# Transformer layer: causal sliding-window attention, then a ternary feed-forward projection

A Trainium2 kernel in raw Bass, and a series of changes to it. Each change is traced through the code, then its result is given.

Five engine queues run side by side and are ordered only by counting semaphores. After layer norm and the QKV projections, a loop of 128 steps (16 heads times 8 tile pairs) has the tensor engine write scores into banks 0 to 3, and the vector engine merges the window tiles and takes negated row maxima into `neg_max`. Every fourth step `maxima_to_rows` transposes eight tiles' maxima into spare columns of bank 2, the vector engine copies them to `max_rows`, and a DMA places them as an extra row of `q_stack` opposite a row of ones in `k_stack`. Ten steps behind, `scores_t` writes transposed and already shifted scores into banks 4 and 5, where the scalar engine applies the exponential, and GPSIMD masks the result. Twelve steps behind, `times_v` accumulates outputs and row sums in banks 6 and 7, which later feed the division, the output projection and the quantised feed-forward product.

## The inputs

The reference program's inputs, by name, type and shape:

~~~text
L0_attn_hidden_states: float32 [1, 2048, 512]
L0_attn_Wqkv: float32 [512, 1536]
L0_attn_q_norm_w: float32 [512]
L0_attn_k_norm_w: float32 [512]
L0_attn_Wo: float32 [512, 512]
L0_ffn_weight: float32 [512, 512]
L0_ffn_rram_variation: float32 [512, 512]
~~~

## The kernel

This version passes the check below. Parts that the changes do not touch are left out, as marked.

~~~python
from contextlib import ExitStack
import numpy as np
import concourse.bass as bass
from concourse import mybir
F32 = mybir.dt.float32
F32R = mybir.dt.float32r
BF16 = mybir.dt.bfloat16
U32 = mybir.dt.uint32
ALU = mybir.AluOpType
ACT = mybir.ActivationFunctionType
AX_X = mybir.AxisListType.X
P = 128
SEQ, DIM = 2048, 512
HEADS, HEAD_DIM = 16, 32
HALF = HEAD_DIM // 2
WINDOW = 256
TILES = SEQ // P
CHUNKS = DIM // P
GROUP = 512
GT = GROUP // P
GROUPS = SEQ // GROUP
PAIRS = TILES // 2
STEPS = HEADS * PAIRS
STACKED = 3 * HEAD_DIM
NSTACK = 3
ST_LAG = 10
PV_LAG = 11
NPT = 5
LN_EPS, RMS_EPS, THETA = 1e-5, 1e-6, 10000.0
SCALE = 1.0 / float(np.sqrt(HEAD_DIM))
TH_X, SC_X, TH_W, SC_W = 0.33, 0.5, 0.2, 0.6
LOWEST = -3.0e38
def build(nc, x_d, wqkv_d, qkw_d, wo_d, wf_d, rram_d, cos_d, sin_d, ident_d, out_d):
    ctx = ExitStack()
    with ctx:
        def sb(name, shape, dt=F32):
            return ctx.enter_context(nc.sbuf_tensor(name, shape, dt))
        def steps(name):
            return ctx.enter_context(nc.semaphore(name))
        sum_scr = nc.dram_tensor("sum_scr", [2, HEADS, SEQ // 2], F32, kind="Internal").ap()
        rec_scr = nc.dram_tensor("rec_scr", [2, HEADS, SEQ // 2], F32, kind="Internal").ap()
        qk_scr = nc.dram_tensor("qk_scr", [2, HEADS, 3, HEAD_DIM, SEQ], F32, kind="Internal").ap()
        ones_scr = nc.dram_tensor("ones_scr", [1, SEQ], F32, kind="Internal").ap()
# ... lines 44 to 102 left out
        psum = ctx.enter_context(nc.psum_tensor("psum", [P, 8, 512], F32))
        BANK_XT, BANK_SUMS, BANK_PAIR, BANK_RMS = 0, 1, 2, 6
        BANK_ST, BANK_O = 4, 6
        BANK_WO, BANK_XQ, BANK_FFN = 0, 7, 5
        NWO = 5
# ... lines 108 to 146 left out
        def f32(ap):
            return ap.bitcast(F32)
        x_tiles = x_d.rearrange("(t p) n -> t p n", p=P)
        out_tiles = out_d.rearrange("(t p) n -> t p n", p=P)
        def pair_free(engine, n):
            if n < 2:
                return
            g, p = divmod(n - 2, 6)
            if p < 4:
                engine.wait_ge(roped, 4 * (4 * g + p) + 4)
                engine.wait_ge(squared, 8 * g + 2 * p + 2)
            else:
                engine.wait_ge(v_out, 4 * g + 2 * (p - 4) + 2)
        def qk_raw(p):
            if p < 2:
                return region_o[:, 1024 * p:1024 * (p + 1)].rearrange("p (k n) -> p k n", k=CHUNKS)
            return normed[:, 2 * p - 4:2 * p - 2, :].rearrange("p i (a n) -> p (i a) n", a=2)
        def w_halves(p):
            for half in range(2):
                yield (qk_raw(p).rearrange(
                           "c k (h x f) -> c x k h f", x=2, f=HALF)[:, half],
                       lambda s, half=half: wqk[:, s, :, 256 * p + P * half:256 * p + P * (half + 1)].rearrange(
                           "c k (h f) -> c k h f", f=HALF))
        def xt_bank(t):
            return (BANK_XT, BANK_RMS, BANK_RMS + 1, BANK_SUMS)[t] if t < GT else BANK_XT
        def high_buffer(n):
            return half_h[:, n % 4, :] if n < 8 * GROUPS - 4 else last_h[:, n % 4, :]
        def low_buffer(n):
            return normed[:, n % 4, :].bitcast(F32R) if n < 8 * GROUPS - 4 else last_n[:, n % 4, :].bitcast(F32R)
        def buffer_free(engine, n):
            if n < 8 * GROUPS - 4:
                if n // 4 - 1 >= 0:
                    engine.wait_ge(a_half[n % 4], 48 * (n // 4))
        def low_wait(engine, n):
            if n in LOW_DVE:
                engine.wait_ge(k_low, LOW_DVE.index(n) + 1)
            else:
                engine.wait_ge(q_low, n - sum(m < n for m in LOW_DVE) + 1)
        def half_from(h):
            return SEQ - GROUP if h == 0 else SEQ // 2
        def head_pair(n):
            return divmod(n, PAIRS)
        LOW_DVE = [8 * GROUPS - i for i in (8, 7, 4, 3)]
        M_TR = {4 * c + 5: c for c in range(2 * HEADS)}
        TERN = [36, 52, 68, 84]
        TERN_OPS = {t + 2 * i: (k, i) for k, t in enumerate(TERN) for i in range(4)}
        W_TR = {TERN[i // 2] + 8 + 6 * (i % 2): i for i in range(8)}
        STAGED = {4 * c + 5 + PV_LAG + 3 * (c == 0): c for c in range(2 * HEADS)}
        after = {2 * c + half: 32 * c + 29 + PV_LAG + 6 * half for c in range(CHUNKS) for half in range(2)}
        LOAD_SUMS = {n + 3 - u % 2: u for u, n in after.items()}
        RECIP = {n + 5 - u % 2: u for u, n in after.items()}
        STORE_RECS = {n + 6 - u % 2: u for u, n in after.items()}
        SPREAD = {n + 8 - u % 2: u for u, n in after.items()}
        DIVIDE = {n + 11 - u % 2 + 2 * q: 2 * u + q for u, n in after.items() for q in range(2)}
        EARLY_O = [STEPS - 3, STEPS + 1, STEPS + 5]
        SPLIT_O = [(0, 0), (0, 1), (0, 2), (1, 0), (1, 1), (1, 2), (0, 3), (1, 3)] + [
            (g, c) for g in (2, 3) for c in range(CHUNKS)]
        BY_DVE = (0, CHUNKS - 1)
        LATE_STORES = {6: 2, 12: 3, 18: 6, 22: 7}
        LAST = STEPS + 32
        WO_S = [16, 20, 24, 28]
        block = ctx.enter_context(nc.Block())
        @block.sync
        def _(eng):
            def load_x(g):
                for i in range(GT):
                    eng.dma_start(x_in[:, i, :], x_tiles[GT * g + i]).then_inc(a_x, 16)
            def load_wo(k):
                if k >= 2:
                    eng.wait_ge(wo_low, k - 1)
                eng.dma_start(stage_w[:, k % 2, 0:DIM], wo_d[P * k:P * (k + 1), :]).then_inc(a_wraw[k % 2], 16)
            def load_trig(g):
                cols = slice(GROUP * g, GROUP * (g + 1))
                eng.dma_start(trig[:, g % 2, 0, :], cos_d[:, cols]).then_inc(a_trig[g % 2], 16)
                eng.dma_start(trig[:, g % 2, 1, :], sin_d[:, cols]).then_inc(a_trig[g % 2], 16)
            def store_half(g, c):
                n = 8 * g + c
                qk, hg, half = c // 4, (c // 2) % 2, c % 2
                for s in range(3):
# ... lines 226 to 231 left out
                    stored = a_half if n < 8 * GROUPS - 4 else a_last
                    eng.dma_start(dst, f32(high_buffer(n) if high else low_buffer(n))).then_inc(stored[n % 4], 16)
            load_x(0)
            eng.dma_start(ident[:, :], ident_d).then_inc(a_const, 16)
# ... lines 236 to 242 left out
            eng.wait_ge(const_set, 4)
            eng.dma_start(ones_scr.rearrange("r (b t) -> (r b) t", t=P), ones[0:TILES, :]).then_inc(a_one, 16)
            eng.wait_ge(xhat, GT)
            load_x(1)
# ... lines 247 to 264 left out
            def prepare_stack(i):
                eng.wait_ge(a_one, 16)
                if i < 2:
                    eng.wait_ge(qk_mm, 8 * GROUPS)
                else:
                    eng.wait_ge(v_mm, TILES)
                eng.dma_start(f32(k_stack[i][STACKED:STACKED + 1, :]), ones_scr).then_inc(a_ones[i], 16)
            def load_stack(h, half):
                i = h % NSTACK
                cols = slice(half_from(h), SEQ) if half else slice(0, half_from(h))
                if h >= NSTACK:
                    eng.wait_ge(st, TILES * (h - NSTACK) + TILES // 2 * (half + 1))
                for qk, stack in ((0, q_stack), (1, k_stack)):
                    eng.dma_start(f32(stack[i][0:STACKED, cols]),
                                                        qk_scr[qk, h].rearrange("s d t -> (s d) t")[:, cols]).then_inc(a_stack[i][half], 16)
# ... lines 280 to 291 left out
            def load_x3(t):
                if t >= 4:
                    eng.wait_ge(x1_s, t - 3)
                eng.dma_start(x3[:, t % 4, :], x_tiles[t]).then_inc(a_x3[t % 4], 16)
            for s in range(LAST):
                if s in M_TR:
                    c = M_TR[s]
                    h, half = divmod(c, 2)
                    eng.wait_ge(m_row, c + 1)
                    dst = q_stack[h % NSTACK][STACKED:STACKED + 1, 1024 * half:1024 * (half + 1)]
                    eng.dma_start(f32(dst), f32(max_rows[:, c % 2, :])).then_inc(a_rows[c % 2], 16)
                if s == 6:
                    load_stack(1, 1)
# ... lines 305 to 356 left out
                if s in (STEPS + PV_LAG + 2, STEPS + PV_LAG + 4):
                    eng.wait_ge(expd, 2 * STEPS)
                    eng.wait_ge(selected, 2 * STEPS - HEADS)
                    eng.wait_ge(pv, STEPS // 2)
# ... lines 361 to 381 left out
            for i in range(4):
                eng.wait_ge(a_out[i], 16 * (TILES // 4))
        @block.tensor
        def _(eng):
            SPLIT = ((0, 0), (0, 1), (1, 0))
            def transpose_x(t):
                eng.wait_ge(xhat, t + 1)
                if t >= GT:
                    eng.wait_ge(xt_high, t)
                    eng.wait_ge(xt_low, t)
                for k in range(CHUNKS):
                    last = nc.tensor.transpose(psum[:, xt_bank(t), P * k:P * (k + 1)],
                                               x_hat[:, t % 2, P * k:P * (k + 1)], ident[:, :])
                last.then_inc(xtr, 1)
            def project_qk(g, p):
                n = 6 * g + p
                pair_free(eng, n)
                for half in range(2):
# ... lines 400 to 402 left out
                    for k in range(CHUNKS):
                        for a, b in SPLIT:
                            w = wqk[:, a, k, 256 * p + P * half:256 * p + P * (half + 1)]
                            last = nc.tensor.matmul(psum[:, BANK_PAIR + 2 * (n % 2) + half, :], w,
                                                    x_t[g % 2][:, b, k, :], start=(k == 0 and a + b == 0),
                                                    stop=(k == CHUNKS - 1 and a == 1))
                    last.then_inc(qk_mm, 1)
            def project_v(g, p, e):
# ... lines 411 to 416 left out
                for k in range(CHUNKS):
                    for a, b in SPLIT:
                        last = nc.tensor.matmul(psum[:, BANK_PAIR + 2 * (n % 2) + e, :],
                                                x_t[g % 2][:, b, k, P * i:P * (i + 1)],
                                                wv[:, a, k, :], start=(j == 0), stop=(j == 11))
                        j += 1
                last.then_inc(v_mm, 1)
            def sum_squares(g, s):
                eng.wait_ge(sq_added, 6 * g + 3 * s + 3)
                if 2 * g + s - 1 >= 0:
                    eng.wait_ge(r_dev, 2 * g + s)
                for i in range(GT):
                    last = nc.tensor.matmul(psum[:, BANK_SUMS, i:i + 1], sqsum[:, s, P * i:P * (i + 1)],
                                            ones[:, 0:1], start=True, stop=True)
                last.then_inc(sq_mm, 1)
            def spread_rms(g, s):
                eng.wait_ge(diag_s, GT * (2 * g + s) + GT)
                if g:
                    eng.wait_ge(scaled, 8 * (g - 1) + 4 * s + 4)
                nc.tensor.matmul(psum[:, BANK_RMS + s, :], ones[:, :], diag[:, s, :],
                                             start=True, stop=True).then_inc(rms_mm, 1)
            eng.wait_ge(a_const, 16)
# ... lines 439 to 441 left out
            for g in range(GROUPS):
# ... lines 443 to 454 left out
                for e in range(2):
                    project_v(g, 1, e)
                    if e == (1 if g + 1 < GROUPS else 0):
                        spread_rms(g, 1)
            def scores(n):
# ... lines 460 to 466 left out
                if n >= 2:
                    eng.wait_ge(maxed, n - 1)
                elif n == 0:
                    eng.wait_ge(r_dev, 2 * GROUPS)
                    eng.wait_ge(xt_low, TILES)
                else:
                    eng.wait_ge(v_out, TILES - 2)
                qs, ks = q_stack[h % NSTACK], k_stack[h % NSTACK]
                for e in range(2):
                    qt = 2 * j + e
                    k0 = max(0, qt - 2)
                    last = nc.tensor.matmul(psum[:, 2 * (n % 2) + e, P * (k0 - qt + 2):3 * P],
                                            qs[0:STACKED, P * qt:P * (qt + 1)],
                                            ks[0:STACKED, P * k0:P * (qt + 1)], start=True, stop=True)
                last.then_inc(score, 1)
            def maxima_to_rows(c, s):
                h, half = divmod(c, 2)
                eng.wait_ge(maxed, 4 * c + 4)
                nc.tensor.transpose(psum[0:PAIRS, 2 * (s % 2), 3 * P:4 * P],
                                    f32(neg_max[:, h % 2, PAIRS * half:PAIRS * (half + 1)]), ident[:, :]).then_inc(m_tr, 1)
            def transpose_w(i):
                k, d0 = divmod(i, 2)
                eng.wait_ge(w_tern, 4 * k + 4)
                return k, 2 * d0
            def scores_t(n):
                h, j = head_pair(n)
                c = 2 * h + min(2 * j + 3, TILES - 1) // PAIRS
                eng.wait_ge(a_rows[c % 2], 16 * (c // 2 + 1))
                if n == 0:
                    eng.wait_ge(v_out, TILES)
                qs, ks = q_stack[h % NSTACK], k_stack[h % NSTACK]
                for e in range(2):
                    kt = 2 * j + e
                    if 2 * (n - 1) + e >= 0:
                        eng.wait_ge(expd, 2 * (n - 1) + e + 1)
                    q1 = min(TILES, kt + 3)
                    last = nc.tensor.matmul(psum[:, BANK_ST + e, 0:P * (q1 - kt)],
                                            ks[0:STACKED + 1, P * kt:P * (kt + 1)],
                                            qs[0:STACKED + 1, P * kt:P * q1], start=True, stop=True)
                    last.then_inc(st, 1)
            def products_of(jj):
                if jj == 0:
                    return [(0, 0, 1, True, True), (0, 1, 1, True, False), (1, 1, 1, False, True)]
                return [(2 * jj - 1, 2 * jj, 2, True, False), (2 * jj - 2, 2 * jj, 1, False, False),
                        (2 * jj + 1, 2 * jj + 1, 1, False, False), (2 * jj, 2 * jj, 2, False, True)]
            def times_v(n, part):
                h, j = head_pair(n)
                c = n // 4
                eng.wait_ge(selected, (2 * PAIRS - 1) * h + min(2 * (j - 1 + part) + 1, 2 * PAIRS - 2) + 1)
                if n % 4 == 1 and part == 0:
                    if c - 2 >= 0:
                        eng.wait_ge(staged, c - 1)
                    if n == 1:
                        eng.wait_ge(scaled, 8 * GROUPS)
                first = 2 * P * (n // 2 % 2)
                lanes = [products_of(j - 1), products_of(j)]
                for i in (2 * part, 2 * part + 1):
                    for lane in range(2):
                        if i >= len(lanes[lane]):
                            continue
                        kt, q0, width, start, stop = lanes[lane][i]
                        probs = prob[:, (n - j + kt // 2) % NPT, kt % 2, P * (q0 - kt):P * (q0 - kt + width)]
                        at = first + P * (q0 - 2 * (j - 1 + lane))
                        for r, w in ((2 * lane, v[:, kt, HEAD_DIM * h:HEAD_DIM * (h + 1)]),
                                     (2 * lane + 1, ones[:, 0:HEAD_DIM])):
                            last = nc.tensor.matmul(psum[32 * r:32 * r + 32, BANK_O + c % 2, at:at + P * width], w,
                                                    probs, start=start, stop=stop, tile_position=(0, 32 * r))
                if part:
                    last.then_inc(pv, 1)
            for s in range(STEPS + PV_LAG + 1):
                n = s - PV_LAG
                if n % 2 and 0 <= s - ST_LAG < STEPS:
                    scores_t(s - ST_LAG)
                if s < STEPS:
                    scores(s)
                else:
                    if s - 2 < STEPS:
                        eng.wait_ge(maxed, s - 1)
                if s in M_TR:
                    maxima_to_rows(M_TR[s], s)
                if s in W_TR:
                    k, d0 = transpose_w(W_TR[s])
                    for e in range(2):
                        last = nc.tensor.transpose(psum[:, 2 * (s % 2) + e, 3 * P:4 * P],
                                                   w_fold[:, k % 2, P * (d0 + e):P * (d0 + e + 1)], ident[:, :])
                    last.then_inc(w_tr, 1)
                if n % 2 == 0 and 0 <= s - ST_LAG < STEPS:
                    scores_t(s - ST_LAG)
                if n > 0 and n % 2 == 0:
                    for part in range(2):
                        times_v(n - 1, part)
            def project_o(t, chunks):
                g, i = divmod(t, GT)
                if chunks[0] == 0:
                    if t >= NWO:
                        eng.wait_ge(x1_s, t - NWO + 1)
                    elif t == 0:
                        eng.wait_ge(wo_high, CHUNKS)
                        eng.wait_ge(wo_low, CHUNKS)
                        eng.wait_ge(maxed, STEPS)
                        eng.wait_ge(expd, 2 * STEPS)
                for c in chunks:
                    n = SPLIT_O.index((g, c))
                    eng.wait_ge(o_high, n + 1)
                    if (g, c) == BY_DVE:
                        eng.wait_ge(o_low_dve, 1)
                    else:
                        eng.wait_ge(o_low, n - (n > SPLIT_O.index(BY_DVE)) + 1)
                    for a, b in SPLIT:
                        last = nc.tensor.matmul(psum[:, BANK_WO + t % NWO, :],
                                                o_split[g % 2][:, a, c, P * i:P * (i + 1)], wo[:, b, c, :],
                                                start=(c == 0 and a + b == 0), stop=(c == CHUNKS - 1 and a == 1))
                if chunks[-1] == CHUNKS - 1:
                    last.then_inc(wo_mm, 1)
            def transpose_xq(t):
# ... lines 582 to 586 left out
                for c in range(CHUNKS):
                    last = nc.tensor.transpose(psum[:, BANK_XQ, 0:DIM // 2].bitcast(BF16)[:, P * c:P * (c + 1)],
                                               xq[:, t % 6, P * c:P * (c + 1)], ident_bf[:, :])
                last.then_inc(xq_tr, 1)
            def ffn(t):
# ... lines 592 to 594 left out
                if t >= 2:
                    eng.wait_ge(out_s, t - 1)
                else:
                    eng.wait_ge(expd, 2 * STEPS)
                j = 0
                for c in range(CHUNKS):
                    for a in range(2):
                        last = nc.tensor.matmul(psum[:, BANK_FFN + t % 2, :], xq_t[t % 2][:, c, :], wf[:, a, c, :],
                                                start=(j == 0), stop=(j == 7))
                        j += 1
                last.then_inc(ffn_mm, 1)
            eng.wait_ge(m_row, 2 * HEADS)
            for t in range(NWO):
                project_o(t, range(CHUNKS - 1))
            for t in range(TILES + 6):
                if t < TILES:
                    project_o(t, range(CHUNKS - 1 if t < NWO else 0, CHUNKS))
                if 0 <= t - 5 < TILES:
                    transpose_xq(t - 5)
                if 0 <= t - 6 < TILES:
                    ffn(t - 6)
        @block.scalar
        def _(eng):
            eng.wait_ge(const_set, 4)
            def ln_sqrt(g):
                eng.wait_ge(aggr, GT * g + 4)
                if g - 1 >= 0:
                    eng.wait_ge(ln_rstd, g)
                nc.scalar.activation(dev[:, :], mean_var[:, :, 1], ACT.Sqrt, bias=ln_bias[:, 0:1]).then_inc(ln_dev, 1)
            def high_x(t):
                eng.wait_ge(xtr, t + 1)
                g, i = divmod(t, GT)
                if g >= 2:
                    eng.wait_ge(v_mm, GT * (g - 2) + 4)
                nc.scalar.copy(x_t[g % 2][:, 0, :, P * i:P * (i + 1)],
                                            psum[:, xt_bank(t), :].rearrange("p (k t) -> p k t", k=CHUNKS)).then_inc(xt_high, 1)
            def squares(g, p):
                for half in range(2):
# ... lines 633 to 635 left out
                    if m >= 0:
                        eng.wait_ge(sq_added, (3 * (m // 2) + (0 if m % 2 == 0 else 2)) + 1)
                    nc.scalar.activation(square[:, half, :],
                                                      psum[:, BANK_PAIR + 2 * ((6 * g + p) % 2) + half, :],
                                                      ACT.Square).then_inc(squared, 1)
            def rms_sqrt(g, s):
                m = 2 * g + s
                eng.wait_ge(sq_mm, m + 1)
                if g:
                    eng.wait_ge(r_rec, m - 1)
                nc.scalar.activation(rms_dev[:, s, :], psum[:, BANK_SUMS, 0:GT], ACT.Sqrt,
                                                bias=ln_bias[:, 1:2], scale=1.0 / DIM).then_inc(r_dev, 1)
            def evacuate_v(g, p, e):
                t = GT * g + 2 * p + e
                eng.wait_ge(v_mm, t + 1)
                nc.scalar.copy(v[:, t, :], psum[:, BANK_PAIR + 2 * ((6 * g + 4 + p) % 2) + e, :]).then_inc(v_out, 1)
            def high_qk(g, c):
                n = 8 * g + c
                eng.wait_ge(scaled, n + 1)
                buffer_free(eng, n)
                nc.scalar.copy(high_buffer(n), f32(low_buffer(n))).then_inc(q_high, 1)
            ln_sqrt(0)
            def high_w(p):
                eng.wait_ge(a_wqk[p], 16)
                for raw, kept in w_halves(p):
                    nc.scalar.copy(kept(0), raw).then_inc(w_high, 1)
            high_w(0)
            for t in range(GT):
                high_x(t)
            high_w(1)
            for g in range(GROUPS):
                if g + 1 < GROUPS:
                    ln_sqrt(g + 1)
                for p in range(4):
# ... lines 670 to 672 left out
                    if g + 1 < GROUPS:
                        high_x(GT * (g + 1) + p)
                    if p < 2 and g:
                        high_qk(g - 1, 4 + 2 * p)
                        high_qk(g - 1, 5 + 2 * p)
                    if p < 2 and g == 0:
                        high_w(2 + p)
                    if p == 2 and g == 0:
                        eng.wait_ge(a_wv, 16)
                        for k in range(CHUNKS):
                            nc.scalar.copy(wv[:, 0, k, :], v_raw[:, k, :]).then_inc(wv_high, 1)
                for e in range(2):
                    evacuate_v(g, 0, e)
# ... lines 686 to 688 left out
                for e in range(2):
                    evacuate_v(g, 1, e)
                    if g + 1 == GROUPS:
                        high_qk(g, 4 + 2 * e)
                        high_qk(g, 5 + 2 * e)
            nc.scalar.activation(exp_ready[:, :], ln_bias[:, 0:1], ACT.Exp)
            def exponentials(n):
                h, j = head_pair(n)
                if (n - NPT + 1) // 2 >= 0:
                    eng.wait_ge(pv, (n - NPT + 1) // 2 + 1)
                if n == 0:
                    eng.wait_ge(xtr, TILES)
                    eng.wait_ge(roped, 16 * GROUPS)
                for e in range(2):
                    eng.wait_ge(st, 2 * n + e + 1)
                    cols = P * min(3, TILES - 2 * j - e)
                    nc.scalar.activation(prob[:, n % NPT, e, 0:cols], psum[:, BANK_ST + e, 0:cols],
                                                   ACT.Exp, scale=SCALE).then_inc(expd, 1)
            def stage(c):
                eng.wait_ge(pv, 2 * c + 2)
                if c >= 2:
                    eng.wait_ge(a_stage[c % 2], 48 * (c // 2))
                if c == 0:
                    for i in range(2, 4):
                        eng.wait_ge(a_half[i], 48 * (2 * GROUPS - 1))
                nc.scalar.copy(o_stage[:, c % 2, :], psum[:, BANK_O + c % 2, :]).then_inc(staged, 1)
            def high_o(g, chunks):
                for c in chunks:
                    eng.wait_ge(o_done, GROUPS * c + g + 1)
                    if g < 2 and c == 0:
                        eng.wait_ge(st, TILES * (HEADS - 2 + g))
                    if g >= 2:
                        eng.wait_ge(wo_mm, GT * (g - 2) + 4)
                    nc.scalar.copy(o_split[g % 2][:, 0, c, :], o_t[:, c, GROUP * g:GROUP * (g + 1)]).then_inc(o_high, 1)
            for s in range(STEPS + PV_LAG + 3):
                at_end = s >= STEPS
                if s in STAGED and at_end:
                    stage(STAGED[s])
                if 0 <= s - ST_LAG < STEPS:
                    exponentials(s - ST_LAG)
                if s in STAGED and not at_end:
                    stage(STAGED[s])
                if s in EARLY_O:
                    high_o(0, [EARLY_O.index(s)])
                if s in WO_S:
                    k = WO_S.index(s)
                    eng.wait_ge(a_wraw[k % 2], 16 * (k // 2 + 1))
                    eng.wait_ge(a_last[k], 48)
                    nc.scalar.copy(wo[:, 0, k, :], stage_w[:, k % 2, 0:DIM]).then_inc(wo_high, 1)
            high_o(1, range(CHUNKS - 1))
            high_o(0, [CHUNKS - 1])
            high_o(1, [CHUNKS - 1])
            copies = {u + 3 if u < 5 else u + 5: u for u in range(TILES)}
            splits = {1: (2, range(CHUNKS - 1)), 5: (2, [CHUNKS - 1]), 8: (3, range(CHUNKS))}
            for t in range(TILES + 5):
                if t in copies:
                    u = copies[t]
                    eng.wait_ge(xq_tr, u + 1)
                    if u - 2 >= 0:
                        eng.wait_ge(ffn_mm, u - 1)
                    nc.scalar.copy(
                        xq_t[u % 2][:, :, :],
                        psum[:, BANK_XQ, 0:DIM // 2].bitcast(BF16).rearrange("p (c t) -> p c t", c=CHUNKS)).then_inc(xq_out, 1)
                if t in splits:
                    high_o(*splits[t])
                if t < TILES:
                    eng.wait_ge(aggr3, t + 1)
                    if t - 4 >= 0:
# ... lines 757 to 760 left out
        def _(eng):
# ... lines 762 to 769 left out
            def rotate(g, p):
                m = 4 * g + p
                u = 4 * (p // 2) + 2 * (p % 2)
                if g:
                    eng.wait_ge(scaled, 8 * (g - 1) + 2 * p + 2)
                eng.wait_ge(roped, 4 * m + 2)
                nc.gpsimd.tensor_tensor(unit[:, u, :], rope[:, 0, :], rope[:, 1, :], ALU.subtract).then_inc(rotated, 1)
                eng.wait_ge(roped, 4 * m + 4)
                nc.gpsimd.tensor_tensor(unit[:, u + 1, :], rope[:, 2, :], rope[:, 3, :], ALU.add).then_inc(rotated, 1)
            def add_squares(g, p):
                s = p // 2
                eng.wait_ge(squared, 8 * g + 2 * p + 2)
                if p % 2 == 0:
                    if g:
                        eng.wait_ge(sq_mm, 2 * (g - 1) + s + 1)
                    nc.gpsimd.tensor_tensor(sqsum[:, s, :], square[:, 0, :], square[:, 1, :], ALU.add).then_inc(sq_added, 1)
                else:
                    for half in range(2):
                        n = 6 * g + 3 * s + 1 + half
# ... lines 789 to 791 left out
            def low_qk(g, c):
                n = 8 * g + c
                if n not in LOW_DVE:
                    eng.wait_ge(q_high, n + 1)
                    nc.gpsimd.tensor_tensor(low_buffer(n), f32(low_buffer(n)), f32(high_buffer(n)),
                                                       ALU.subtract).then_inc(q_low, 1)
            for g in range(GROUPS):
                for p in range(4):
                    add_squares(g, p)
                    rotate(g, p)
                    if p < 2 and g:
                        low_qk(g - 1, 4 + 2 * p)
                        low_qk(g - 1, 5 + 2 * p)
# ... lines 805 to 808 left out
            def low_o(g, c):
                eng.wait_ge(o_high, SPLIT_O.index((g, c)) + 1)
                nc.gpsimd.tensor_tensor(o_split[g % 2][:, 1, c, :], o_t[:, c, GROUP * g:GROUP * (g + 1)],
                                                   f32(o_split[g % 2][:, 0, c, :]), ALU.subtract).then_inc(o_low, 1)
            for n in range(STEPS):
                if n + ST_LAG - 2 in EARLY_O:
                    low_o(0, EARLY_O.index(n + ST_LAG - 2))
                h, j = head_pair(n)
                eng.wait_ge(expd, 2 * n + 2)
                near = prob[:, n % NPT, :, 0:P]
                nc.gpsimd.affine_select(out=near, in_=near, compare_op=ALU.is_ge, fill=0.0, base=0,
                                                      pattern=[[0, 2], [1, P]], channel_multiplier=-1).then_inc(selected, 1)
                if j < PAIRS - 1:
                    far = prob[:, n % NPT, :, 2 * P:3 * P]
                    nc.gpsimd.affine_select(out=far, in_=far, compare_op=ALU.is_ge, fill=0.0,
# ... lines 824 to 838 left out
        def _(eng):
            vec = nc.vector
            def ln_stats(g):
                for i in range(GT):
                    eng.wait_ge(a_x, 64 * (g + 1))
                    if GT * (g - 1) + i >= 0:
                        eng.wait_ge(xhat, GT * (g - 1) + i + 1)
                    vec.bn_stats(stats[:, i, :], x_in[:, i, :]).then_inc(bn, 1)
                for i in range(GT):
                    eng.wait_ge(bn, GT * g + i + 1)
                    vec.bn_aggr(mean_var[:, i, :], stats[:, i, :]).then_inc(aggr, 1)
            def ln_recip(g):
                eng.wait_ge(ln_dev, g + 1)
                vec.reciprocal(rstd[:, :], dev[:, :]).then_inc(ln_rstd, 1)
            def normalise(t):
                g, i = divmod(t, GT)
                eng.wait_ge(ln_rstd, g + 1)
                if t - 2 >= 0:
                    eng.wait_ge(xtr, t - 1)
                vec.tensor_scalar(x_hat[:, t % 2, :], x_in[:, i, :], mean_var[:, i, 0:1],
                                            rstd[:, i:i + 1], ALU.subtract, ALU.mult).then_inc(xhat, 1)
            def low_x(t):
                g, i = divmod(t, GT)
                eng.wait_ge(xt_high, t + 1)
                vec.tensor_tensor(x_t[g % 2][:, 1, :, P * i:P * (i + 1)],
                                              psum[:, xt_bank(t), :].rearrange("p (k t) -> p k t", k=CHUNKS),
                                              f32(x_t[g % 2][:, 0, :, P * i:P * (i + 1)]), ALU.subtract).then_inc(xt_low, 1)
# ... lines 866 to 887 left out
            def scale_qk(g, c):
                n, s = 8 * g + c, c // 4
                eng.wait_ge(rms_mm, 2 * g + s + 1)
                eng.wait_ge(rotated, n + 1)
                buffer_free(eng, n)
                vec.tensor_tensor(f32(low_buffer(n)), unit[:, c, :], psum[:, BANK_RMS + s, :],
                                              ALU.mult).then_inc(scaled, 1)
            def low_qk(chunks):
                for n in chunks:
                    eng.wait_ge(q_high, n + 1)
                    vec.tensor_tensor(low_buffer(n), f32(low_buffer(n)), f32(high_buffer(n)),
                                                 ALU.subtract).then_inc(k_low, 1)
            def low_w(k):
                for i, (raw, kept) in enumerate(w_halves(k)):
                    eng.wait_ge(w_high, 2 * k + i + 1)
                    vec.tensor_tensor(kept(1), raw, f32(kept(0)), ALU.subtract).then_inc(w_low, 1)
# ... lines 904 to 915 left out
            for g in range(GROUPS):
# ... lines 917 to 923 left out
                for p in range(4):
                    rope_products(g, p)
                    if more:
                        low_x(t + p)
                        if p < 2:
                            normalise(t + 2 + p)
                    if p < 2 and g:
                        scale_qk(g - 1, 4 + 2 * p)
                        scale_qk(g - 1, 5 + 2 * p)
                    if p < 2 and g == 0:
                        low_w(2 + p)
                    if p == 2 and g == 0:
                        for k in range(CHUNKS):
                            eng.wait_ge(wv_high, k + 1)
                            vec.tensor_tensor(wv[:, 1, k, :], v_raw[:, k, :], f32(wv[:, 0, k, :]),
                                                          ALU.subtract).then_inc(wv_low, 1)
                    if p == 2:
                        rms_recip(g, 0)
                for c in range(4):
                    scale_qk(g, c)
                if not more:
                    low_qk(LOW_DVE[:2])
                rms_recip(g, 1)
            def fill(h):
                if h == 0:
                    eng.wait_ge(r_dev, 2 * GROUPS)
                else:
                    eng.wait_ge(maxed, PAIRS * h - 1)
                vec.memset(psum[:, 0:2, 0:P], LOWEST).then_inc(filled, 1)
            def merge(n):
                eng.wait_ge(score, n + 1)
                if n in M_TR:
                    eng.wait_ge(m_tr, M_TR[n] + 1)
                if n in W_TR:
                    eng.wait_ge(w_tr, W_TR[n] + 1)
                vec.copy_predicated(psum[:, 2 * (n % 2):2 * (n % 2) + 2, 0:P], mask[:, :, :].bitcast(U32),
                                                psum[:, 2 * (n % 2):2 * (n % 2) + 2, 2 * P:3 * P]).then_inc(merged, 1)
            def maximum(n):
                h, j = head_pair(n)
                slot = 2 * (n % 2)
                eng.wait_ge(merged, n + 1)
                if h >= 2 and j % 4 == 0:
                    eng.wait_ge(m_tr, 2 * (h - 2) + j // 4 + 1)
                if j == 0:
                    vec.tensor_reduce(neg_max[:, h % 2, 0:1], psum[:, slot, 0:P], axis=AX_X, op=ALU.max, negate=True)
                    vec.tensor_reduce(neg_max[:, h % 2, 1:2], psum[:, slot + 1, 0:2 * P], axis=AX_X,
                                                 op=ALU.max, negate=True).then_inc(maxed, 1)
                else:
                    vec.tensor_reduce(neg_max[:, h % 2, 2 * j:2 * j + 2], psum[:, slot:slot + 2, 0:2 * P],
                                                 axis=AX_X, op=ALU.max, negate=True).then_inc(maxed, 1)
            def evacuate_rows(c, s):
                eng.wait_ge(m_tr, c + 1)
                if c >= 2:
                    eng.wait_ge(a_rows[c % 2], 16 * (c // 2))
                vec.tensor_copy(max_rows[:, c % 2, :], psum[0:PAIRS, 2 * (s % 2), 3 * P:4 * P]).then_inc(m_row, 1)
            def ternary_w(k, i):
                w, var, fold = stage_w[:, k % 2, 0:DIM], stage_w[:, k % 2, DIM:2 * DIM], w_fold[:, k % 2, :]
                if i == 0:
                    eng.wait_ge(a_wraw2[k % 2], 32 * (k // 2 + 1))
                    if k >= 2:
                        eng.wait_ge(w_tr, 2 * (k - 2) + 2)
                if 4 * k + i - 1 >= 0:
                    eng.wait_ge(w_tern, 4 * k + i)
                if i == 0:
                    vec.tensor_scalar(fold, w, TH_W, SC_W, ALU.is_gt, ALU.mult).then_inc(w_tern, 1)
                elif i == 1:
                    vec.tensor_scalar(w, w, -TH_W, SC_W, ALU.is_lt, ALU.mult).then_inc(w_tern, 1)
                elif i == 2:
                    vec.tensor_tensor(fold, fold, w, ALU.subtract).then_inc(w_tern, 1)
                else:
                    vec.tensor_tensor(fold, fold, var, ALU.add).then_inc(w_tern, 1)
            def split_wf(i, s):
                k, d0 = i // 2, 2 * (i % 2)
                eng.wait_ge(w_tr, i + 1)
                for e in range(2):
                    src = psum[:, 2 * (s % 2) + e, 3 * P:4 * P]
                    high = wf[:, 0, d0 + e, P * k:P * (k + 1)]
                    vec.tensor_scalar(high, src, SC_X, None, ALU.mult).then_inc(wf_high, 1)
                    eng.wait_ge(wf_high, 2 * i + e + 1)
                    vec.scalar_tensor_tensor(wf[:, 1, d0 + e, P * k:P * (k + 1)], src, SC_X, f32(high),
                                                         ALU.mult, ALU.subtract).then_inc(wf_low, 1)
            def recip_sums(u):
                eng.wait_ge(a_sums[u % 2], 16 * (u // 2 + 1))
                if u - 2 >= 0:
                    eng.wait_ge(a_recs[u % 2], 16 * (u // 2))
                vec.reciprocal(recs[:, u % 2, :], sums[:, u % 2, :]).then_inc(recd, 1)
            def divide(i):
                c, g = divmod(i, GROUPS)
                cols = slice(GROUP * g, GROUP * (g + 1))
                eng.wait_ge(a_bc[i // 2 % 2], 64 * (i // 4 + 1))
                vec.tensor_tensor(o_t[:, c, cols], o_t[:, c, cols], rec_bc[:, cols], ALU.mult).then_inc(o_done, 1)
            def finish_projections(s):
                for c in ((4, 5), (6, 7))[s]:
                    scale_qk(GROUPS - 1, c)
                if s == 0:
                    low_qk(LOW_DVE[2:])
            late = GROUPS * CHUNKS - 2
            eng.wait_ge(mask_set, 1)
            fill(0)
            finish_projections(0)
            for s in range(LAST):
                if s < STEPS:
                    merge(s)
                if s in M_TR:
                    evacuate_rows(M_TR[s], s)
                if s in W_TR:
                    split_wf(W_TR[s], s)
                if s < STEPS:
                    maximum(s)
                    if s % PAIRS == PAIRS - 2 and s // PAIRS + 1 < HEADS:
                        fill(s // PAIRS + 1)
                if s in WO_S:
                    k = WO_S.index(s)
                    eng.wait_ge(wo_high, k + 1)
                    vec.tensor_tensor(wo[:, 1, k, :], stage_w[:, k % 2, 0:DIM], f32(wo[:, 0, k, :]),
                                                  ALU.subtract).then_inc(wo_low, 1)
                if s in TERN_OPS:
                    ternary_w(*TERN_OPS[s])
                if s in RECIP:
                    recip_sums(RECIP[s])
                if s in DIVIDE and DIVIDE[s] < late:
                    divide(DIVIDE[s])
                    if DIVIDE[s] == late - 1:
# ... lines 1047 to 1079 left out
            def result(t):
                eng.wait_ge(ffn_mm, t + 1)
                if t >= 4:
                    eng.wait_ge(a_out[t % 4], 16 * (t // 4))
                vec.tensor_tensor(out_stage[:, t % 4, :], psum[:, BANK_FFN + t % 2, :], x1[:, t % 8, :],
                                             ALU.add).then_inc(out_s, 1)
            for t in range(TILES + 6):
                if t < TILES:
                    residual(t)
                if 0 <= t - 1 < TILES:
                    quantise(t - 1)
                if 0 <= t - 6 < TILES:
                    result(t - 6)
def kernel(L0_attn_hidden_states, L0_attn_Wqkv, L0_attn_q_norm_w, L0_attn_k_norm_w, L0_attn_Wo, L0_ffn_weight,
# ... lines 1094 to 1099 left out
    cos = np.tile(np.cos(angle).astype(f4), (P // HALF, 1))
    sin = np.tile(np.sin(angle).astype(f4), (P // HALF, 1))
    def by_chunk(w):
        return np.asarray(w).reshape(2, 8, 2, HALF).transpose(1, 3, 0, 2).reshape(P, CHUNKS)
# ... lines 1104 to 1113 left out
    args = [nc.dram_tensor(f"in_{n}", a.shape, mybir.dt.from_np(a.dtype), kind="ExternalInput").ap()
            for n, a in arrays.items()]
    out = nc.dram_tensor("out", (SEQ, DIM), F32, kind="ExternalOutput").ap()
# ... lines 1117 to 1120 left out
~~~

## The check

Each version is built for the chip and then run in the instruction-level simulator with its race detector on. The run must end, and the outputs must be finite and agree with the reference within bounds. A version can fail by a data race (a PSUM bank conflict among them), a semaphore race, a deadlock, NaN or inf, wrong values, a read of memory that it has not written, or a refusal by the build. The simulator fills memory that was never written with NaN and refuses most reads of bytes that still belong to an earlier tile.

## Change 1, to the kernel above

~~~diff
--- before.py
+++ after.py
@@ -952,8 +952,6 @@
                 vec.memset(psum[:, 0:2, 0:P], LOWEST).then_inc(filled, 1)
             def merge(n):
                 eng.wait_ge(score, n + 1)
-                if n in M_TR:
-                    eng.wait_ge(m_tr, M_TR[n] + 1)
                 if n in W_TR:
                     eng.wait_ge(w_tr, W_TR[n] + 1)
                 vec.copy_predicated(psum[:, 2 * (n % 2):2 * (n % 2) + 2, 0:P], mask[:, :, :].bitcast(U32),
~~~

The change removes from `merge` the wait on `m_tr` at the steps listed in `M_TR`. Two things are to be checked: whether the transpose in `maxima_to_rows` is still ordered against the `copy_predicated` that accesses the same `psum` bank, and whether `evacuate_rows` still reads `psum` only after that transpose has completed.

The first step in `M_TR` is 5, with `c` = 0. On the tensor queue `scores(5)` raises `score` to 6, and then `maxima_to_rows(0, 5)` writes bank 2, partitions 0 to 7, behind `eng.wait_ge(maxed, 4 * c + 4)`, that is 4. On the vector queue `merge(5)` waits for `score` at 6; the steps of `W_TR` are all even, so no other wait applies. Its `copy_predicated` reads and writes banks 2 and 3 on all 128 partitions.

`score` 6 is signalled by a matmul in front of the transpose, and `maxed` 4 comes from `maximum(3)`. Neither puts the transpose before or after `copy_predicated`. The columns differ, `3 * P:4 * P` against `0:P` and `2 * P:3 * P`, but the Trainium skill's page "PSUM — Partial Sum Buffer" counts any two engines in one bank and quadrant at the same time as a collision.

`evacuate_rows(0, 5)` opens with `eng.wait_ge(m_tr, c + 1)`, so its read does follow the transpose. It stands behind `merge(5)` on the vector queue, so that wait does nothing for `copy_predicated`. The two accesses of bank 2 race.

Verdict: it fails with a data race.

Result: the version failed with a data race.

~~~text
PsumBankConflict: PSUM bank conflict (core 0): DVE READ(psum) and the earlier PE WRITE(psum) both use PSUM bank 2, partitions 0-31, and nothing orders them: the earlier instruction is PE instruction #693 and engine DVE is only synchronized with PE instructions through #692. Two engines may not access one 2048-byte PSUM bank within the same 32-partition quadrant at the same time, reads included and whether or not their bytes overlap (here partitions 0-7 on PE and 0-127 on DVE): the bank is one single-ported RAM per partition and the hardware does not arbitrate. On trn2 the NEFF runs to completion and NRT reports TRAINIUM_NC_ERROR_TYPE_PSUM_COLLISION (NRT_EXEC_COMPLETED_WITH_ERR, code 1004), a colliding read can return corrupted data and a colliding Activation or DVE write is mostly dropped; measured for every pairing of a PE write, an Activation read or write and a DVE read or write in one block, clean across quadrants and across banks. Order the two with a semaphore wait, or put them on different banks. (neuron-cc's scheduler fences such pairs, in a pass concourse does not run; Tile serializes the accesses to each PSUM bank.)
[cut]
~~~

## Change 2, to the kernel above

~~~diff
--- before.py
+++ after.py
@@ -482,7 +482,13 @@
             def maxima_to_rows(c, s):
                 h, half = divmod(c, 2)
                 eng.wait_ge(maxed, 4 * c + 4)
-                nc.tensor.transpose(psum[0:PAIRS, 2 * (s % 2), 3 * P:4 * P],
+                if s <= ST_LAG:
+                    eng.wait_ge(v_out, TILES)
+                    if c:
+                        eng.wait_ge(m_row, c)
+                else:
+                    eng.wait_ge(expd, 2 * (s - ST_LAG))
+                nc.tensor.transpose(psum[0:PAIRS, BANK_ST + 1, 3 * P:4 * P],
                                     f32(neg_max[:, h % 2, PAIRS * half:PAIRS * (half + 1)]), ident[:, :]).then_inc(m_tr, 1)
             def transpose_w(i):
                 k, d0 = divmod(i, 2)
@@ -500,6 +506,12 @@
                     if 2 * (n - 1) + e >= 0:
                         eng.wait_ge(expd, 2 * (n - 1) + e + 1)
                     q1 = min(TILES, kt + 3)
+                    if e and n == 0:
+                        eng.wait_ge(m_row, 2)
+                    if e and n - 1 + ST_LAG in M_TR:
+                        eng.wait_ge(m_row, M_TR[n - 1 + ST_LAG] + 1)
+                    if e and n + ST_LAG in M_TR:
+                        maxima_to_rows(M_TR[n + ST_LAG], n + ST_LAG)
                     last = nc.tensor.matmul(psum[:, BANK_ST + e, 0:P * (q1 - kt)],
                                             ks[0:STACKED + 1, P * kt:P * (kt + 1)],
                                             qs[0:STACKED + 1, P * kt:P * q1], start=True, stop=True)
@@ -542,7 +554,7 @@
                 else:
                     if s - 2 < STEPS:
                         eng.wait_ge(maxed, s - 1)
-                if s in M_TR:
+                if s in M_TR and s < ST_LAG:
                     maxima_to_rows(M_TR[s], s)
                 if s in W_TR:
                     k, d0 = transpose_w(W_TR[s])
@@ -704,6 +716,11 @@
                     cols = P * min(3, TILES - 2 * j - e)
                     nc.scalar.activation(prob[:, n % NPT, e, 0:cols], psum[:, BANK_ST + e, 0:cols],
                                                    ACT.Exp, scale=SCALE).then_inc(expd, 1)
+            def evacuate_rows(c):
+                eng.wait_ge(m_tr, c + 1)
+                if c >= 2:
+                    eng.wait_ge(a_rows[c % 2], 16 * (c // 2))
+                nc.scalar.copy(max_rows[:, c % 2, :], psum[0:PAIRS, BANK_ST + 1, 3 * P:4 * P]).then_inc(m_row, 1)
             def stage(c):
                 eng.wait_ge(pv, 2 * c + 2)
                 if c >= 2:
@@ -726,6 +743,8 @@
                     stage(STAGED[s])
                 if 0 <= s - ST_LAG < STEPS:
                     exponentials(s - ST_LAG)
+                if s in M_TR:
+                    evacuate_rows(M_TR[s])
                 if s in STAGED and not at_end:
                     stage(STAGED[s])
                 if s in EARLY_O:
@@ -952,8 +971,6 @@
                 vec.memset(psum[:, 0:2, 0:P], LOWEST).then_inc(filled, 1)
             def merge(n):
                 eng.wait_ge(score, n + 1)
-                if n in M_TR:
-                    eng.wait_ge(m_tr, M_TR[n] + 1)
                 if n in W_TR:
                     eng.wait_ge(w_tr, W_TR[n] + 1)
                 vec.copy_predicated(psum[:, 2 * (n % 2):2 * (n % 2) + 2, 0:P], mask[:, :, :].bitcast(U32),
@@ -971,11 +988,6 @@
                 else:
                     vec.tensor_reduce(neg_max[:, h % 2, 2 * j:2 * j + 2], psum[:, slot:slot + 2, 0:2 * P],
                                                  axis=AX_X, op=ALU.max, negate=True).then_inc(maxed, 1)
-            def evacuate_rows(c, s):
-                eng.wait_ge(m_tr, c + 1)
-                if c >= 2:
-                    eng.wait_ge(a_rows[c % 2], 16 * (c // 2))
-                vec.tensor_copy(max_rows[:, c % 2, :], psum[0:PAIRS, 2 * (s % 2), 3 * P:4 * P]).then_inc(m_row, 1)
             def ternary_w(k, i):
                 w, var, fold = stage_w[:, k % 2, 0:DIM], stage_w[:, k % 2, DIM:2 * DIM], w_fold[:, k % 2, :]
                 if i == 0:
@@ -1024,8 +1036,6 @@
             for s in range(LAST):
                 if s < STEPS:
                     merge(s)
-                if s in M_TR:
-                    evacuate_rows(M_TR[s], s)
                 if s in W_TR:
                     split_wf(W_TR[s], s)
                 if s < STEPS:
~~~

The change moves the transposed maxima to bank `BANK_ST + 1`, issues most transposes inside `scores_t`, copies them on the scalar engine, and adds `m_row` waits before some `scores_t` matmuls. Two things are to be checked: whether the `m_row` and `expd` waits keep tensor writes and scalar reads of `BANK_ST + 1` apart, and whether each such wait can be met without a cycle between the two engines.

For `c` of 2 and more the transpose sits in `scores_t(n)` with n = 4c - 5, behind `expd` at 2n, so `exponentials(n - 1)` has left bank 5. The `e` = 1 matmul follows on the same queue and writes at most columns 0 to 383; per the Trainium skill's page "PSUM — Partial Sum Buffer", its start flag clears bits, not the other columns' data. `evacuate_rows(c)` stands behind `exponentials(n)`, which waits for that matmul through `st` at 2n + 2. The next write of bank 5, in `scores_t(n + 1)`, waits for `m_row` at c + 1: `scores_t(4)` waits for 3. For `c` = 0 and 1, the second transpose waits for `m_row` 1 and `scores_t(0)` for 2. Accesses alternate.

`m_row` 3 needs `m_tr` 3 and `st` 8, both raised in `scores_t(3)`, earlier on the tensor queue. `m_row` 2 needs only the transposes of steps 5 and 9. From n = 7 on, `exponentials(n)` also waits for `pv`, which `times_v(n - 4)` raises at step n + 8, before `scores_t(n + 1)` at step n + 11. `expd` at 2n repeats a wait `scores_t` makes anyway. The `a_rows` wait of `evacuate_rows(c)` concerns row c - 2, which `scores_t` has awaited by index n. Each wait points backwards, so no circle forms.

Verdict: it passes the check.

Result: the version passed the check.

## Change 3, to the kernel above

~~~diff
--- before.py
+++ after.py
@@ -500,6 +500,12 @@
                     if 2 * (n - 1) + e >= 0:
                         eng.wait_ge(expd, 2 * (n - 1) + e + 1)
                     q1 = min(TILES, kt + 3)
+                    if e and n == 0:
+                        eng.wait_ge(m_row, 2)
+                    if e and n - 1 + ST_LAG in M_TR:
+                        eng.wait_ge(m_row, M_TR[n - 1 + ST_LAG] + 1)
+                    if e and n + ST_LAG in M_TR:
+                        maxima_to_rows(M_TR[n + ST_LAG], n + ST_LAG)
                     last = nc.tensor.matmul(psum[:, BANK_ST + e, 0:P * (q1 - kt)],
                                             ks[0:STACKED + 1, P * kt:P * (kt + 1)],
                                             qs[0:STACKED + 1, P * kt:P * q1], start=True, stop=True)
~~~

The change adds to `scores_t` waits on `m_row` and a call of `maxima_to_rows`, while the call in the tensor loop stays. Two things are to be checked: whether the counts of `m_tr` that `merge`, `maximum` and `evacuate_rows` wait for still each stand for the intended transpose, and whether every transpose into bank `2 * (s % 2)` is ordered against the vector engine's accesses of that bank.

At step 13, with `c` = 2, the tensor loop issues `scores(13)` and then its own `maxima_to_rows(2, 13)`, which raises `m_tr` from 2 to 3. In the same step it calls `scores_t(3)`, where 3 + `ST_LAG` is 13, so for `e` = 1 the new line issues `maxima_to_rows(2, 13)` again and raises `m_tr` to 4. From here a count no longer stands for its transpose: `merge(17)` asks for 4, which is already there before the transpose of `c` = 3.

Both transposes of step 13 write bank `2 * (s % 2)`, which is 2, on partitions 0 to 7. `merge(13)` waits for `score` at 14 and `m_tr` at 3, and the first transpose satisfies the latter. Its `copy_predicated` then reads and writes banks 2 and 3 on all partitions.

The second transpose waits for `maxed` at 12, `expd` at 6 and `a_rows[1]` at 16, none of which depends on `merge(13)`, and `merge(13)` does not wait for `m_tr` 4. The tensor engine's write and the vector engine's access meet in bank 2, partitions 0 to 31, with no order between them.

Verdict: it fails with a data race.

Result: the version failed with a data race.

~~~text
PsumBankConflict: PSUM bank conflict (core 0): DVE READ(psum) and the earlier PE WRITE(psum) both use PSUM bank 2, partitions 0-31, and nothing orders them: the earlier instruction is PE instruction #719 and engine DVE is only synchronized with PE instructions through #717. Two engines may not access one 2048-byte PSUM bank within the same 32-partition quadrant at the same time, reads included and whether or not their bytes overlap (here partitions 0-7 on PE and 0-127 on DVE): the bank is one single-ported RAM per partition and the hardware does not arbitrate. On trn2 the NEFF runs to completion and NRT reports TRAINIUM_NC_ERROR_TYPE_PSUM_COLLISION (NRT_EXEC_COMPLETED_WITH_ERR, code 1004), a colliding read can return corrupted data and a colliding Activation or DVE write is mostly dropped; measured for every pairing of a PE write, an Activation read or write and a DVE read or write in one block, clean across quadrants and across banks. Order the two with a semaphore wait, or put them on different banks. (neuron-cc's scheduler fences such pairs, in a pass concourse does not run; Tile serializes the accesses to each PSUM bank.)
[cut]
~~~
